# A change to a kernel

A Trainium2 kernel in raw Bass. Each change is traced through the code before it is run; then its result is given, and at the end why.

## The inputs

From the reference program:

~~~python
kernel_name = 'mk_decoder_postln_d1_seqx_r4_24ba00'
~~~

The reference program's inputs, by name, type and shape:

~~~text
x: float32 [8, 256, 256]
ctx_1024: float32 [8, 256, 256]
L0_attn_W_kv: float32 [256, 64]
L0_attn_g_kv: float32 [64]
L0_attn_W_kdec: float32 [64, 256]
L0_attn_W_vdec: float32 [64, 256]
L0_attn_W_q: float32 [256, 128]
L0_attn_W_qdec: float32 [128, 256]
L0_attn_W_krope: float32 [256, 512]
L0_attn_W_qrope: float32 [128, 512]
L0_attn_W_o: float32 [256, 256]
L0_xattn_W: float32 [256, 256]
L0_xattn_b: float32 [256]
L0_ffn_Wg: float32 [256, 8]
L0_ffn_bg: float32 [8]
L0_ffn_W1: float32 [8, 256, 1024]
L0_ffn_b1: float32 [8, 1024]
L0_ffn_W2: float32 [8, 1024, 256]
L0_ffn_b2: float32 [8, 256]
~~~

## The kernel

This version passes the check below. Parts that the changes do not touch are left out, as marked.

~~~python
import concourse.bass as bass
from concourse import mybir
from collections import Counter
from contextlib import ExitStack
F32 = mybir.dt.float32
F16 = mybir.dt.float16
BF16 = mybir.dt.bfloat16
I32 = mybir.dt.int32
ACT = mybir.ActivationFunctionType
ALU = mybir.AluOpType
AX = mybir.AxisListType
P = 128
B, T, D = 8, 256, 256
TT = T // P
DC = D // P
H = 16
HD = D // H
RD = 32
QK = 64
KVR, QR = 64, 128
E, F = 8, 1024
EW = 2 * D * F // P
PIECE = F
PIECES = EW // PIECE
EARLY = 4
FC = F // P
NT = B * TT
TOK = B * T
N_TILES = (2 * TOK + E * (P - 1)) // P
ROWS = TOK + P
W_SCALE = 64.0
RMS_EPS, LN_EPS = 1e-6, 1e-5
SELF_SCALE = float(HD + RD) ** -0.5
CROSS_SCALE = float(HD) ** -0.5
C_COS = 0
C_SIN = C_COS + T
C_ID = C_SIN + T
C_REV = C_ID + P
C_CNT = C_REV + E
C_LT = C_CNT + NT
C_TILE = C_LT + E * E
C_LANE = C_TILE + N_TILES
C_TOK1 = C_LANE + P
C_DUMMY = C_TOK1 + NT
C_EP = C_DUMMY + 1
C_E16 = C_EP + E
C_RP = C_E16 + E
C_ALL = C_RP + 1
M_QUERY = 0
M_KEY = M_QUERY + P
M_HALF = M_KEY + P
M_UP = M_HALF + 2 * P
M_ALL = M_UP + P
UNITS = {
# ... lines 55 to 67 left out
TENSOR_ORDER = """
# ... lines 69 to 95 left out
SCALAR_ORDER = """
# ... lines 97 to 117 left out
VECTOR_ORDER = """
# ... lines 119 to 137 left out
GPSIMD_ORDER = """
# ... lines 139 to 147 left out
SYNC_ORDER = """
# ... lines 149 to 159 left out
SCORE_PAIRS = """
# ... lines 161 to 164 left out
SWAPS = 4
LAST = [(0, 2), (2, 6), (6, 10), (10, 14), (14, 16)]
SEEN, FIRST = 5, 11
GATE = [(0, 0, SEEN * TT), (1, SEEN * TT, NT)]
LATE = [(5, 0), (5, 1), (5, 2), (5, 3), (6, 0), (6, 1), (4, 0), (4, 1), (4, 2), (4, 3), (7, 3), (6, 2), (6, 3), (7, 0), (7, 1), (7, 2)]
def pairs_in_turn():
    uses = [x for x in order(TENSOR_ORDER) if x[0] in ("self_max", "cross_max", "stack", "self_exp", "cross_exp")]
    return {use: int(bit) for use, bit in zip(uses, SCORE_PAIRS.replace("\n", ""))}
def order(text):
    for token in text.split():
        name, batch = token.split(".")
        unit, k = (name, 0) if name in UNITS else (name[:-1], int(name[-1]))
        yield UNITS[unit], k, int(batch)
def decoder_layer(nc, x, ctx_in, w_kv, g_kv, w_q, wq_content, wq_rope, wk_content, wk_rope, wv, wo, wx,
                  x_by_feature, xb, wg, bg, w_exp, b1t, b2, table, masks, out, x2_rows, acc_rows):
    stack = ExitStack()
    with stack:
        def sb(name, shape, dt=F32):
            return stack.enter_context(nc.sbuf_tensor(name, shape, dt))
        def sem(name):
            return stack.enter_context(nc.semaphore(name))
        tab = sb("tab", [P, C_ALL])
        ident = tab[:, C_ID:C_ID + P]
# ... lines 188 to 194 left out
        W_KV, W_Q, W_QR = 0, DC * KVR, DC * (KVR + QR)
        W_KR = W_QR + H * RD
        W_QC = W_KR + DC * H * RD
        W_KC = W_QC + H * HD
        W_V = W_KC + H * HD
        W_ALL = W_V + D
# ... lines 201 to 209 left out
        EW2, W2_AT = 2 * EW, 2 * DC * F
        w_sb = sb("w_sb", [P, E * EW2], F16)
        tail = w_sb[:, EARLY * EW2:E * EW2].bitcast(F32)
        def piece_parts(e, j):
            if j < DC:
                return [w_sb[:, bass.ds(e * EW2 + (a * DC * F + j * F), F)] for a in range(2)]
            at = e * EW2 + (W2_AT + (j - DC) * 2 * PIECE)
            both = w_sb[:, bass.ds(at, 2 * PIECE)].rearrange("p (f a d) -> p f a d", a=2, d=D)
            return [both[:, :, a, :] for a in range(2)]
        def staged(stage, j):
            return stage if j < DC else stage.rearrange("p (f d) -> p f d", d=D)
# ... lines 221 to 280 left out
        slot_w = sb("slot_w", [P, N_TILES])
        slot_t = [sb(f"slot_t{i}", [P, N_TILES]) for i in range(3)]
# ... lines 283 to 287 left out
        xg = [x_sb[:, i, :] for i in range(2)]
        xparts = xT[0][:, :].bitcast(F16).rearrange("p (u k c t) -> p u k c t", u=2, k=2, c=DC)
        xh = [xparts[:, i, 0, :, :] for i in range(2)]
        xl = [xparts[:, i, 1, :, :] for i in range(2)]
        act = probs[:, 0:4, :].rearrange("p a n -> p (a n)").rearrange("p (u f t) -> p u f t", u=2, f=FC)
        ah = wp[:, 0:2 * FC * P].rearrange("p (u f t) -> p u f t", u=2, f=FC)
        al = wp[:, 2 * FC * P:4 * FC * P].rearrange("p (u f t) -> p u f t", u=2, f=FC)
        yb = [x1[:, i, :] for i in range(2)]
        fin = w_sb[:, 0:NT * D * 2].bitcast(F32).rearrange("p (t d) -> p t d", d=D)
        fsmall = x2T[:, :, :].rearrange("p c t -> p (c t)")
        fst = fsmall[:, 0:NT * 6].rearrange("p (t s) -> p t s", s=6)
        fmv = fsmall[:, NT * 6:NT * 8].rearrange("p (t s) -> p t s", s=2)
        frs, fnb = fsmall[:, NT * 8:NT * 9], fsmall[:, NT * 9:NT * 10]
        W_RAW = [[(W_KV, W_QR, P)], [(W_QR, W_QC, P)], [(W_QC, W_KC, P), (W_KC, W_ALL, KVR)]]
        raw_xc, raw_cont = tail[:, 11264:11264 + W_QC], tail[:, 8192:8192 + W_ALL - W_QC]
        raw_masks = probs[:, :, :].rearrange("p a n -> p (a n)")[:, 0:M_ALL]
        ps_p = [stack.enter_context(nc.psum_tensor(f"scores{i}", [P, 2, 512], F32)) for i in range(2)]
        ps_x = [stack.enter_context(nc.psum_tensor(f"bank{i}", [P, 512], F32)) for i in range(4)]
        bank = [ps_p[i][:, j, :] for i in range(2) for j in range(2)] + [a[:, :] for a in ps_x]
        pair = pairs_in_turn()
        ps_kvT, ps_v = ps_x[1], ps_x[3]
        ps_ct = [ps_x[i] for i in (2, 3)]
        ps_rank = [ps_x[3], bank[1]]
        ps_slots = [ps_x[3][:, 0:2 * P], bank[1][:, T:T + 2 * P]]
        ps_fin = [ps_x[3], bank[1]]
        ps_kv, ps_q = ps_x[1], ps_x[1]
        ps_qk = [ps_x[i] for i in (2, 1)]
        ps_max = [ps_x[i] for i in (0, 2)]
        ps_o = [[ps_x[i] for i in (0, 2)], [ps_x[i] for i in (1, 0)]]
# ... lines 317 to 357 left out
        pe_xc, a_xc = sem("pe_stacks_transposed"), sem("stacks_ready")
        v_x2 = sem("x2_ready")
        x2_st = [sem(f"x2_stored{i}") for i in range(2)]
        pe_x2T, a_x2T = sem("pe_x2_transposed"), sem("x2T_ready")
        pe_lg, v_lg = sem("pe_logits"), sem("logits_ready")
        v_var0, p_rs0 = sem("kv_variance_ready"), sem("kv_root_ready")
        v_var = [sem(f"variance_ready{i}") for i in range(2)]
        p_rs = [sem(f"inverse_root_ready{i}") for i in range(2)]
        v_varf, p_rsf = sem("final_variance_ready"), sem("final_root_ready")
        v_ch = sem("vector_chain")
        b2_ld = sem("b2_loaded")
        v_rl, a_re, v_m, v_ms = sem("shifted_logits"), sem("gate_exp"), sem("choices_ready"), sem("choices_summed")
        pe_rank, v_key, v_oh, a_oh, pe_slot = sem("pe_ranks"), sem("slots_known"), sem("onehots_ready"), sem("slot_values_ready"), sem("pe_slots")
        v_S, v_sel, pe_fin = sem("slots_kept"), sem("tiles_selected"), sem("pe_slot_table")
        v_te, v_rows = sem("tile_experts_ready"), sem("slot_rows_ready")
        g_ld = [sem(f"slots_gathered{i}") for i in range(2)]
        pe_ft, a_xh, v_xl = sem("pe_slots_transposed"), sem("slots_high"), sem("slots_low")
        pe_h, a_g = sem("pe_hidden"), sem("hidden_act")
        v_ah, v_al = sem("hidden_high"), sem("hidden_low")
        pe_y, v_yt, v_y = sem("pe_expert_out"), sem("expert_biased"), sem("expert_weighted")
        sc_st = sem("scatter_added")
        f_ld = [sem(f"sums_loaded{i}") for i in range(len(LAST))]
        v_nb, v_f, a_f, f_st = sem("final_shift_ready"), sem("final_ready"), sem("final_ready_scalar"), sem("out_stored")
        def raw(at, n, rows=P):
            return raw_xc[0:rows, at:at + n] if at < W_QC else raw_cont[0:rows, at - W_QC:at - W_QC + n]
# ... lines 383 to 406 left out
        def piece(k, b):
            n = 4 * b + k
            stage = (wstage_early, wstage_late)[n >= EARLY * PIECES][k % 2]
            e, j = divmod(n, PIECES) if n < EARLY * PIECES else LATE[n - EARLY * PIECES]
            return n, stage, (n // 2 + 1) * 16, e, j
        block = stack.enter_context(nc.Block())
        @block.sync
        def _(sp):
            for u, k, b in order(SYNC_ORDER):
# ... lines 416 to 421 left out
                elif u == "load_constants":
                    for dst, src in const_loads[k]:
                        sp.dma_start(dst, src).then_inc((r_ld + [t_ld, c_ld])[k], 16)
                    if k == 4:
                        sp.wait_ge(c_ms, 1)
                        sp.dma_start(x2_rows[TOK:ROWS, :], oP[0][:, 0, :]).then_inc(z_st, 16)
                        sp.dma_start(acc_rows[TOK:ROWS, :], oP[0][:, 0, :]).then_inc(z_st, 16)
                elif u == "move_rope":
                    sp.wait_ge(p_qkl, b * 4 + k // 2 + 1)
# ... lines 431 to 456 left out
                        sp.wait_ge(w_lo[k % 2], n // 2)
                    if n >= EARLY * PIECES and k % 2:
                        sp.wait_ge(pe_qk, B * 4)
                        sp.wait_ge(pe_ct, B * 2)
                        sp.wait_ge(pe_v, B)
                    sp.dma_start(stage.unsqueeze(1), w_pieces[:, e * PIECES + j:e * PIECES + j + 1, :]).then_inc(w_ld[k % 2], 16)
            sp.wait_ge(pe_n1[0], B)
            sp.wait_ge(pe_n1[1], B)
            sp.dma_start(b2_sb, b2.rearrange("e d -> (e d)").partition_broadcast(P)).then_inc(b2_ld, 16)
            sp.wait_ge(sc_st, 16 * N_TILES)
            for k, (t0, t1) in enumerate(LAST):
                sp.dma_start(fin[:, t0:t1, :], acc_st_rows[:, t0:t1, :]).then_inc(f_ld[k], 16)
            for k, (t0, t1) in enumerate(LAST):
                sp.wait_ge(a_f, k + 1)
                if k == len(LAST) - 1:
                    sp.wait_ge(v_f, 1)
                sp.dma_start(out_rows[:, t0:t1, :], fin[:, t0:t1, :]).then_inc(f_st, 16)
            sp.wait_ge(f_st, 16 * len(LAST))
        @block.gpsimd
        def _(pool):
            nc.gpsimd.memset(minus_half[:, :], -0.5)
            nc.gpsimd.memset(oP[0][:, 0, :], 0.0)
            nc.gpsimd.memset(x1s[:, :, :, 3 * HD:], 0.0)
            nc.gpsimd.memset(cs[:, :, :, 3 * HD:], 0.0)
            nc.gpsimd.memset(v_sb[:, :, :, :], 1.0)
            nc.gpsimd.memset(c_sb[:, :, :, :], 1.0).then_inc(c_ms, 1)
            def gather(n):
                if n >= 2:
                    pool.wait_ge(pe_ft, n - 1)
                nc.gpsimd.indirect_dma_start(
                    out=xg[n % 2], out_offset=None, in_=x2_rows[0:SEEN * T, :] if n < FIRST else x2_rows[:, :],
                    in_offset=bass.IndirectOffsetOnAxis(ap=slot_row[:, n:n + 1], axis=0)).then_inc(g_ld[n % 2], 16)
            def inverse_root(value, have, n, done):
                pool.wait_ge(have, n)
                nc.gpsimd.tensor_tensor(value, value, minus_half[:, 0:value.shape[1]], ALU.pow).then_inc(done, 1)
            for u, k, b in order(GPSIMD_ORDER):
                if u == "split_low":
                    n, stage, _, e, j = piece(k, b)
                    pool.wait_ge(w_hi, n + 1)
                    hi, lo = piece_parts(e, j)
                    raw_piece = staged(stage, j)
                    nc.gpsimd.tensor_scalar(raw_piece, raw_piece, W_SCALE, None, ALU.mult).then_inc(p_ws, 1)
                    pool.wait_ge(p_ws, n // 2 + 1)
                    nc.gpsimd.tensor_tensor(lo, raw_piece, hi, ALU.subtract).then_inc(w_lo[k % 2], 1)
                elif u == "x_low":
                    pool.wait_ge(a_xT, b + 1)
                    nc.gpsimd.tensor_tensor(xTl[b % 2], x_sb[:, :, :], xTh[b % 2], ALU.subtract).then_inc(p_xT, 1)
                elif u == "latents_root":
                    inverse_root(rs[:, :], v_var0, b + 1, p_rs0)
                elif u == "rotate":
                    if b == 0 and k == 0:
                        pool.wait_ge(t_ld, 32)
                    pool.wait_ge(v_sw, b * 4 + k + 1)
                    nc.gpsimd.tensor_tensor(
                        swap[k][:, :, :], swap[k][:, :, :],
                        tab[:, C_SIN:C_SIN + T].unsqueeze(1).broadcast_to([P, 2, T]), ALU.mult).then_inc(p_sin, 1)
                elif u == "add":
                    pool.wait_ge(p_sin, b * 4 + k + 1)
                    nc.gpsimd.tensor_tensor(rope[:, k, :, :], rope[:, k, :, :], swap[k][:, :, :], ALU.add).then_inc(p_qk, 1)
                elif u == "low":
                    pool.wait_ge(a_qkh, b * 4 + k + 1)
                    nc.gpsimd.tensor_tensor(rope16[:, k, 1, :], rope[:, k, :, :].rearrange("p a t -> p (a t)"), rope16[:, k, 0, :],
                                            ALU.subtract).then_inc(p_qkl, 1)
                elif u == "self_root":
                    inverse_root(rstd[0][:, :], v_var[0], b + 1, p_rs[0])
                elif u == "cross_root":
                    inverse_root(rstd[1][:, :], v_var[1], b + 1, p_rs[1])
                elif u == "self_scale":
                    pool.wait_ge(v_x1, b + 1)
                    pool.wait_ge(a_x1h, b + 1)
                    nc.gpsimd.tensor_tensor(
                        x1s[:, :, :, HD:2 * HD].rearrange("p t h d -> p (t h) d"),
                        x1[:, :, :].rearrange("p t (h d) -> p (t h) d", d=HD),
                        x1s[:, :, :, 0:HD].rearrange("p t h d -> p (t h) d"), ALU.subtract).then_inc(p_x1l, 1)
                elif u == "context":
                    pool.wait_ge(a_ch, b + 1)
                    nc.gpsimd.tensor_tensor(
                        cs[:, :, :, 2 * HD:3 * HD].rearrange("p t h d -> p (t h) d"),
                        ctx_raw[:, :, :].rearrange("p t (h d) -> p (t h) d", d=HD),
                        cs[:, :, :, 0:HD].rearrange("p t h d -> p (t h) d"), ALU.subtract).then_inc(p_cl, 1)
                elif u == "gather_first":
                    pool.wait_ge(v_rows, 1)
                    pool.wait_ge(x2_st[0], 32 * SEEN)
                    pool.wait_ge(z_st, 32)
                    gather(0)
                    gather(1)
                elif u == "keep":
                    if b == 0:
                        pool.wait_ge(c_ld, 16 * len(const_loads[4]))
                    pool.wait_ge(v_x1, b + 1)
                    if b:
                        pool.wait_ge(v_r[1], b)
                    nc.gpsimd.tensor_tensor(x1_prev[:, :, :], x1[:, :, :], xb_sb[:, :].unsqueeze(1).broadcast_to([P, TT, D]),
                                            ALU.add).then_inc(p_prev, 1)
            def scatter(n):
                pool.wait_ge(v_y, n + 1)
                if n:
                    pool.wait_ge(sc_st, 16 * n)
                nc.gpsimd.indirect_dma_start(
                    out=acc_rows[:, :], out_offset=bass.IndirectOffsetOnAxis(ap=slot_row[:, n:n + 1], axis=0),
                    in_=yb[n % 2], in_offset=None, compute_op=ALU.add).then_inc(sc_st, 16)
            AHEAD = 4
            pool.wait_ge(x2_st[1], 32 * (B - SEEN))
            for n in range(2, AHEAD):
                gather(n)
            for n in range(N_TILES):
                if n + AHEAD - 1 == FIRST:
                    pool.wait_ge(v_rows, 2)
                if n and n + AHEAD - 1 < N_TILES:
                    gather(n + AHEAD - 1)
                scatter(n)
            pool.wait_ge(sc_st, 16 * N_TILES)
            for k, (t0, t1) in enumerate(LAST):
                inverse_root(frs[:, t0:t1], v_varf, k + 1, p_rsf)
        @block.scalar
        def _(act_e):
            act_e.wait_ge(c_ms, 1)
            def by_head(a):
                return a.rearrange("p t (h d) -> p (t h) d", d=HD)
            def part(a, n):
                return a[:, :, :, n * HD:(n + 1) * HD].rearrange("p t h d -> p (t h) d")
            def slots_high(n, u, source):
                act_e.wait_ge(pe_ft, n + 1)
                nc.scalar.activation(xh[u].rearrange("p c t -> p (c t)"), source[:, 0:D], ACT.Copy).then_inc(a_xh, 1)
            def gate_exp(g, t0, t1):
                act_e.wait_ge(v_rl, g + 1)
                nc.scalar.activation(exps[:, t0:t1, :], shift[:, t0:t1, :], ACT.Exp).then_inc(a_re, 1)
            def gate_values(t):
                act_e.wait_ge(v_oh, t + 1)
                nc.scalar.activation(oh_vals[:, t % 2, :, 0, :], oh_row[:, t % 2, :, :], ACT.Identity,
                                     scale=tab[:, C_TOK1 + t:C_TOK1 + t + 1])
                for c in range(2):
                    last = nc.scalar.activation(oh_vals[:, t % 2, c, 1, :], oh_row[:, t % 2, c, :], ACT.Identity,
                                                scale=rs1[:, 4 + c, t:t + 1])
                last.then_inc(a_oh, 1)
            done = Counter()
            for u, k, b in order(SCALAR_ORDER):
                if u == "projections_high":
                    act_e.wait_ge(r_ld[k], 16 * len(const_loads[k]))
                    for at, end, rows in W_RAW[k]:
                        last = nc.scalar.activation(wph[0:rows, at:end], raw(at, end - at, rows), ACT.Copy, scale=W_SCALE)
# ... lines 598 to 603 left out
                elif u == "content":
                    act_e.wait_ge(pe_ct, b * 2 + k + 1)
                    if b:
                        for i in range(4 * k, 4 * k + 4):
                            act_e.wait_ge(c_mv[i], b * 16)
                    nc.scalar.activation(cont16[:, k, 0, :], ps_ct[k][:, :], ACT.Copy, scale=1.0 / W_SCALE).then_inc(a_ct, 1)
                elif u == "kv_squares":
                    act_e.wait_ge(pe_qkv, b + 1)
# ... lines 612 to 616 left out
                elif u == "q_latents":
                    act_e.wait_ge(pe_qkv, b + 1)
                    if b:
                        act_e.wait_ge(pe_qk, b * 4)
                        act_e.wait_ge(pe_ct, b * 2)
                    nc.scalar.activation(qch[:, :], ps_q[:, 128:128 + T], ACT.Copy, scale=1.0 / W_SCALE).then_inc(a_qc, 1)
                elif u == "values":
                    act_e.wait_ge(pe_v, b + 1)
                    if b:
                        act_e.wait_ge(pe_pv[0], b * 4)
                    nc.scalar.activation(part(v_sb, 0), ps_v[:, :].rearrange("p (s d) -> p s d", d=HD), ACT.Copy,
                                         scale=1.0 / W_SCALE).then_inc(a_v, 1)
                elif u == "cast":
                    act_e.wait_ge(p_qk, b * 4 + k + 1)
# ... lines 631 to 674 left out
                elif u == "split_high":
# ... lines 676 to 694 left out
                    if n >= EARLY * PIECES + 15:
                        act_e.wait_ge(pe_pv[1], B * 4)
                    nc.scalar.activation(piece_parts(e, j)[0], staged(stage, j), ACT.Copy, scale=W_SCALE).then_inc(w_hi, 1)
                elif u in ("self_pv", "cross_pv"):
                    a = 0 if u == "self_pv" else 1
# ... lines 700 to 726 left out
            def hidden(n, u, e, half):
                act_e.wait_ge(pe_h, n * 2 + half + 1)
                for f in range(4 * half, 4 * half + 4):
                    last = nc.scalar.activation(
                        act[:, u, f, :], bank[2 + 2 * u + half][:, (f % 4) * P:(f % 4 + 1) * P], ACT.Gelu,
                        bias=b1_sb[:, bass.ds(e * FC + f, 1)], scale=1.0 / W_SCALE)
                last.then_inc(a_g, 1)
            def tile(n, u, split, following=True):
                e = act_e.value_load(tile_e[0:1, bass.ds(n, 1)], min_val=0, max_val=E - 1)
                if split is not None:
                    act_e.wait_ge(v_al, split)
                hidden(n, u, e, 0)
                if following:
                    slots_high(n + 1, 1 - u, bank[0])
                hidden(n, u, e, 1)
# ... lines 742 to 744 left out
                if n in (2, 3, 4):
                    gate_values(GATE[1][1] + 2 * (n - 2))
                    gate_values(GATE[1][1] + 2 * (n - 2) + 1)
            act_e.wait_ge(v_te, 2)
            with act_e.Fori(0, (N_TILES - 2 - FIRST) // 2) as j:
                for u in range(2):
                    tile(j * 2 + FIRST + u, (1 + u) % 2, j * 4 + 2 * u + 2 * (FIRST - 1))
            tile(N_TILES - 2, 1, 2 * (N_TILES - 3))
            tile(N_TILES - 1, 0, 2 * (N_TILES - 2), False)
            for k, (t0, t1) in enumerate(LAST):
                act_e.wait_ge(v_nb, k + 1)
                for t in range(t0, t1 - (k == len(LAST) - 1)):
                    last = nc.scalar.activation(fin[:, t, :], fin[:, t, :], ACT.Identity, bias=fnb[:, t:t + 1], scale=frs[:, t:t + 1])
                last.then_inc(a_f, 1)
        @block.vector
        def _(dve):
            chain = {"n": 0}
            def link(ins, plain=False):
                chain["n"] += 1
                ins.then_inc(v_ch, 1)
                dve.wait_ge(v_ch, chain["n"])
                if plain:
                    nc.vector.memset(spare[:, 0:1], 0.0)
# ... lines 768 to 771 left out
            def layer_norm(x, a):
                for t in range(TT):
                    last = nc.vector.bn_stats(stats[a][:, t, :], x[:, t, :])
                link(last, plain=True)
                for t in range(TT):
                    last = nc.vector.bn_aggr(mv[a][:, t, :], stats[a][:, t, :])
                link(last)
                nc.vector.tensor_scalar(rstd[a][:, :], mv[a][:, :, 1], LN_EPS, None, ALU.add).then_inc(v_var[a], 1)
            def layer_norm_scale(x, a, b, ready):
                dve.wait_ge(p_rs[a], b + 1)
                for t in range(TT):
                    last = nc.vector.tensor_scalar(x[:, t, :], x[:, t, :], mv[a][:, t, 0:1], rstd[a][:, t:t + 1],
                                                   ALU.subtract, ALU.mult)
                last.then_inc(ready, 1)
# ... lines 786 to 800 left out
            def max_transposed(a, b):
                dve.wait_ge(pe_mT[a], b + 1)
                if b:
                    dve.wait_ge(pe_t[a], b * (H // 2))
                nc.vector.tensor_copy(mT[a][:, :], ps_max[a][:, 0:T // 2].bitcast(BF16)).then_inc(v_mT[a], 1)
            def over_e(a):
                return a.unsqueeze(2).broadcast_to([P, a.shape[1], E])
            def low_slots(n, u, source):
                dve.wait_ge(a_xh, n + 1)
                nc.vector.tensor_tensor(xl[u].rearrange("p c t -> p (c t)"), source[:, 0:D],
                                        xh[u].rearrange("p c t -> p (c t)"), ALU.subtract).then_inc(v_xl, 1)
            def gate_shift(g, t0, t1):
                at = slice(t0, t1)
                link(nc.vector.tensor_reduce(rs1[:, 0, at], logits[:, at, :], axis=AX.X, op=ALU.max))
                nc.vector.tensor_tensor(shift[:, at, :], logits[:, at, :], over_e(rs1[:, 0, at]), ALU.subtract).then_inc(v_rl, 1)
            def gate_choose(g, t0, t1):
                at = slice(t0, t1)
                dve.wait_ge(a_re, g + 1)
# ... lines 819 to 837 left out
                link(nc.vector.tensor_tensor(rs1[:, 4:6, at], rs1[:, 2:4, at], rs1[:, 6:7, at].broadcast_to([P, 2, t1 - t0]), ALU.mult))
            def gate_slots(g, t0, t1):
                at, n = slice(t0, t1), t1 - t0
                dve.wait_ge(pe_rank, g + 1)
# ... lines 842 to 857 left out
            def gate_onehots(t):
                if t >= 2:
                    dve.wait_ge(pe_slot, 2 * (t - 1))
                lanes = tab[:, C_LANE:C_LANE + P].unsqueeze(1).broadcast_to([P, 2, P])
                for o, i in ((oh_lane, 2), (oh_row, 0)):
                    last = nc.vector.tensor_tensor(o[:, t % 2, :, :], lanes,
                                                   rs1[:, i:i + 2, t].unsqueeze(2).broadcast_to([P, 2, P]), ALU.is_equal)
                last.then_inc(v_oh, 1)
            def count_tiles(count, tiles, scratch):
                over = scratch[:, 0:E * NT].rearrange("p (e k) -> p e k", e=E)
                link(nc.vector.tensor_tensor(over, count[:, :].unsqueeze(2).broadcast_to([P, E, NT]),
                                             tab[:, C_CNT:C_CNT + NT].unsqueeze(1).broadcast_to([P, E, NT]), ALU.is_gt))
                link(nc.vector.tensor_reduce(tiles[:, :], over, axis=AX.X, op=ALU.add))
            def tiles_before(start, tiles, scratch):
                earlier = scratch[:, 0:E * E].rearrange("p (e k) -> p e k", e=E)
                link(nc.vector.tensor_tensor(earlier, tiles[:, :].unsqueeze(1).broadcast_to([P, E, E]),
                                             tab[:, C_LT:C_LT + E * E].rearrange("p (e k) -> p e k", e=E), ALU.mult))
                link(nc.vector.tensor_reduce(start[:, :], earlier, axis=AX.X, op=ALU.add))
            def tile_choice(i0, i1, start, tiles, scratch):
                n = i1 - i0
                nc.vector.tensor_scalar(slot_t[2][:, i0:i1], tab[:, C_TILE:C_TILE + n], own[:, 3:4], None, ALU.is_equal).then_inc(v_sel, 1)
                link(nc.vector.tensor_tensor(start[:, :], start[:, :], tiles[:, :], ALU.add))
                past = scratch[:, 0:n * E].rearrange("p (i e) -> p i e", e=E)
                link(nc.vector.tensor_tensor(past, tab[:, C_TILE:C_TILE + n].unsqueeze(2).broadcast_to([P, n, E]),
                                             start[:, :].unsqueeze(1).broadcast_to([P, n, E]), ALU.is_ge))
                link(nc.vector.tensor_reduce(slot_t[0][:, i0:i1], past, axis=AX.X, op=ALU.add))
                nc.vector.tensor_scalar(tile_e[:, i0:i1], slot_t[0][:, i0:i1], float(E - 1), None, ALU.min).then_inc(v_te, 1)
# ... lines 885 to 1059 left out
            def gate_late_rows():
                dve.wait_ge(pe_fin, 2)
                at, n = slice(FIRST, N_TILES), N_TILES - FIRST
                link(nc.vector.tensor_copy(slot_t[0][:, at], ps_fin[1][:, 0:n]))
                link(nc.vector.tensor_copy(slot_w[:, at], ps_fin[1][:, n:2 * n]))
                link(nc.vector.tensor_scalar(slot_t[1][:, at], slot_t[0][:, at], 0.0, tab[:, C_DUMMY:C_DUMMY + 1],
                                             ALU.is_equal, ALU.mult))
                link(nc.vector.tensor_tensor(slot_t[0][:, at], slot_t[0][:, at], slot_t[1][:, at], ALU.add))
                nc.vector.tensor_scalar(slot_row[:, at], slot_t[0][:, at], -1.0, None, ALU.add).then_inc(v_rows, 1)
            def split_hidden(n, u, half):
                dve.wait_ge(a_g, n * 2 + half + 1)
                at = slice(4 * half, 4 * half + 4)
                nc.vector.tensor_copy(ah[:, u, at, :], act[:, u, at, :]).then_inc(v_ah, 1)
                dve.wait_ge(v_ah, n * 2 + half + 1)
                nc.vector.tensor_tensor(al[:, u, at, :], act[:, u, at, :], ah[:, u, at, :], ALU.subtract).then_inc(v_al, 1)
            def weigh(n, u, after):
                e = dve.value_load(tile_e[0:1, bass.ds(n, 1)], min_val=0, max_val=E - 1)
                dve.wait_ge(pe_y, n + 1)
                if after is not None:
                    dve.wait_ge(sc_st, after)
                nc.vector.scalar_tensor_tensor(yb[u], bank[6 + u][:, 0:D], 1.0 / W_SCALE,
                                               b2_sb[:, bass.ds(e * D, D)], ALU.mult, ALU.add).then_inc(v_yt, 1)
                dve.wait_ge(v_yt, n * 2 + 1)
                nc.vector.scalar_tensor_tensor(yb[u], bank[6 + u][:, D:2 * D], 1.0 / W_SCALE, yb[u],
                                               ALU.mult, ALU.add).then_inc(v_yt, 1)
                dve.wait_ge(v_yt, n * 2 + 2)
                nc.vector.tensor_scalar(yb[u], yb[u], slot_w[:, bass.ds(n, 1)], None, ALU.mult).then_inc(v_y, 1)
            def tile(n, u, following=True):
                split_hidden(n, u, 0)
                if following:
                    low_slots(n + 1, 1 - u, bank[0])
                split_hidden(n, u, 1)
            dve.wait_ge(v_lg, B)
            gate_shift(*GATE[1])
            dve.wait_ge(v_te, 1)
            dve.wait_ge(v_rows, 1)
# ... lines 1096 to 1098 left out
            for n in range(FIRST):
# ... lines 1100 to 1109 left out
                elif n == 5:
                    dve.wait_ge(pe_slot, 2 * NT)
                    nc.vector.tensor_tensor(slots_all, ps_slots[1], slots_kept, ALU.add).then_inc(v_S, 1)
                elif n == 6:
# ... lines 1114 to 1116 left out
            with dve.Fori(0, (N_TILES - 2 - FIRST) // 2) as j:
                for u in range(2):
                    tile(j * 2 + FIRST + u, (1 + u) % 2)
                    weigh(j * 2 + FIRST - 1 + u, u % 2, (j * 2 + FIRST - 2 + u) * 16)
            tile(N_TILES - 2, 1)
            weigh(N_TILES - 3, 0, (N_TILES - 4) * 16)
            split_hidden(N_TILES - 1, 0, 0)
            weigh(N_TILES - 2, 1, (N_TILES - 3) * 16)
            split_hidden(N_TILES - 1, 0, 1)
            weigh(N_TILES - 1, 0, (N_TILES - 2) * 16)
            def last_shift(k):
                dve.wait_ge(p_rsf, k + 1)
                at = slice(*LAST[k])
                link(nc.vector.tensor_tensor(fnb[:, at], fmv[:, at, 0], frs[:, at], ALU.mult))
                nc.vector.tensor_scalar(fnb[:, at], fnb[:, at], -1.0, None, ALU.mult).then_inc(v_nb, 1)
            for k, (t0, t1) in enumerate(LAST):
                dve.wait_ge(f_ld[k], 16)
                for t in range(t0, t1):
                    last = nc.vector.bn_stats(fst[:, t, :], fin[:, t, :])
                link(last)
                for t in range(t0, t1):
                    last = nc.vector.bn_aggr(fmv[:, t, :], fst[:, t, :])
                link(last)
                nc.vector.tensor_scalar(frs[:, t0:t1], fmv[:, t0:t1, 1], LN_EPS, None, ALU.add).then_inc(v_varf, 1)
                if k:
                    last_shift(k - 1)
            last_shift(len(LAST) - 1)
            t = NT - 1
            nc.vector.tensor_scalar(fin[:, t, :], fin[:, t, :], fmv[:, t, 0:1], frs[:, t:t + 1], ALU.subtract, ALU.mult).then_inc(v_f, 1)
        @block.tensor
        def _(pe):
            mm = nc.tensor.matmul
            def three(o, lhs, rhs, first=True, final=True):
                mm(o, lhs[0], rhs[0], start=first, stop=False, skip_group_check=True)
                mm(o, lhs[0], rhs[1], start=False, stop=False, skip_group_check=True)
                return mm(o, lhs[1], rhs[0], start=False, stop=final, skip_group_check=True)
            def w_part(at, n, rows=P):
                return wph[0:rows, at:at + n], wpl[0:rows, at:at + n]
            def transpose_max(a, b):
                pe.wait_ge(v_nm[a], b + 1)
                out_b = ps_max[a][:, 0:T // 2].bitcast(BF16)
                for t in range(TT):
                    last = nc.tensor.transpose(out_b[:, t * P:(t + 1) * P], negm[a][:, t, :], ident_b[:, :])
                last.then_inc(pe_mT[a], 1)
            def weighted_values(g, values, causal):
                for k in range(TT):
                    for j in range(4):
                        h = 4 * g + j
                        o = ps_o[0 if causal else 1][g % 2][32 * j:32 * j + 32, :]
                        if k == 0 or not causal:
                            last = mm(o[:, 0:T], values[:, k, h, :], probs[:, g % 2 * 4 + j, k * T:(k + 1) * T],
                                      start=(k == 0), stop=(k == 1), skip_group_check=True)
                        else:
                            last = mm(o[:, P:T], values[:, k, h, :], probs[:, g % 2 * 4 + j, T:T + P],
                                      start=False, stop=True, skip_group_check=True)
                last.then_inc(pe_pv[0 if causal else 1], 1)
            def by_token(a):
                for t in range(TT):
                    for g in range(4):
                        last = nc.tensor.transpose(ps_tok[a][t][:, g * P:(g + 1) * P], oP[a][:, g, t * P:(t + 1) * P], ident)
                last.then_inc(pe_n1[a], 1)
            def back(a):
                for c in range(DC):
                    for t in range(TT):
                        last = nc.tensor.transpose(ps_back[a][:, c * T + t * P:c * T + (t + 1) * P],
                                                   o_tok[:, t, c * P:(c + 1) * P], ident)
                last.then_inc(pe_n2[a], 1)
            def project_heads(a, w):
                for t in range(TT):
                    for c in range(DC):
                        last = mm(ps_out[a][:, t * D:(t + 1) * D], oT[:, c, t * P:(t + 1) * P], w[:, c, :],
                                  start=(c == 0), stop=(c == DC - 1))
                last.then_inc(pe_w[a], 1)
            def self_max_part(h, part, b):
                hp, rows, s = h // 2, slice(QK * (h % 2), QK * (h % 2) + QK), ps_p[pair["self_max", h // 2, b]][:, h % 2, :]
                q, key = qk16[rows, hp, 0, 0:T], qk16[rows, hp, 0, T:2 * T]
                if part == 0:
                    return mm(s[:, 0:P], q[:, 0:P], key[:, 0:P], start=True, stop=False, skip_group_check=True)
                if part == 3:
                    return mm(s[:, P:3 * P], q[:, P:T], key[:, 0:T], start=False, stop=False, skip_group_check=True)
                at, half = (0, 2 * P)[part // 3], part % 3 - 1
                return mm(s[:, at + half * QK:at + P], half_b[rows, half, :], mask_b[rows, 0:P - half * QK],
                          start=False, stop=half == 1, skip_group_check=True)
# ... lines 1200 to 1215 left out
            def cross_exp_part(h, part, b):
                hp, r, t = h // 2, QK * (h % 2), part // 2
                rows, s = slice(r, r + QK), ps_p[pair["cross_exp", h // 2, b]][:, h % 2, t * T:(t + 1) * T]
                if part % 2 == 0:
                    return mm(s, xc[rows, hp, 1, t * P:(t + 1) * P], xc[rows, hp, 0, :], start=True, stop=False)
                return mm(s, ident_b[rows, r + hp:r + hp + 1].broadcast_to([QK, P]), mT[1][rows, :], start=False, stop=True)
            def cross_max_part(h, t, b):
                hp, rows = h // 2, slice(QK * (h % 2), QK * (h % 2) + QK)
                return mm(ps_p[pair["cross_max", h // 2, b]][:, h % 2, t * T:(t + 1) * T], xc[rows, hp, 0, t * P:(t + 1) * P], xc[rows, hp, 1, :],
                          start=True, stop=True)
            def gate_ranks(g, t0, t1):
                pe.wait_ge(v_m, g + 1)
                pe.wait_ge(v_ms, 1)
# ... lines 1229 to 1243 left out
            def gate_scatter(g, t, first, last=None):
                pe.wait_ge(a_oh, t + 1)
                for c in range(2):
                    mm(ps_slots[g], oh_lane[:, t % 2, c, :], oh_vals[:, t % 2, c, :, :].rearrange("p a l -> p (a l)"),
                       start=(t == first and c == 0), stop=(t == (last or first + 1) and c == 1)).then_inc(pe_slot, 1)
            def gate_table(g, slots, i0, i1):
                pe.wait_ge(v_S, SEEN + g)
                pe.wait_ge(v_sel, g + 1)
                for i in range(2):
                    last = mm(ps_fin[g][:, i * (i1 - i0):(i + 1) * (i1 - i0)], slots_of(slots, i), slot_t[2][:, i0:i1], start=True, stop=True)
                last.then_inc(pe_fin, 1)
            def slots_of(slots, i):
                return slots[:, i * P:(i + 1) * P]
            at, covered = Counter(), {}
            def once(semaphore, value):
                if value > covered.get(id(semaphore), 0):
                    covered[id(semaphore)] = value
                    pe.wait_ge(semaphore, value)
            held = [None, None]
            def slots_in(n, u, loaded, target):
                pe.wait_ge(g_ld[u], loaded)
                for c in range(DC):
                    last = nc.tensor.transpose(target[:, c * P:(c + 1) * P], xg[u][:, c * P:(c + 1) * P], ident)
                last.then_inc(pe_ft, 1)
            def pair_free(i):
                if held[i]:
                    once(*held[i])
            def bank0_free():
                once(v_n1[1], at["cross_norm"])
                once(v_r[1], at["cross_out"])
                once(a_o[1], at["cross_pv1"])
                once(a_n2[0], at["self_back"])
                once(v_mT[0], at["self_negate"])
                once(v_n1[0], at["self_norm"])
                once(v_r[0], at["self_out"])
                once(a_o[0], at["self_pv0"])
            def bank1_free():
                once(a_n2[1], at["cross_back"])
                once(v_n1[1], at["cross_norm"])
                once(a_o[1], at["cross_pv0"])
                once(v_xl, at["first_slots"])
                once(v_kvT, at["kv_transpose"])
                once(v_qc, at["latents"])
                once(v_sw, at["rope1"])
            def bank2_free():
                once(v_ct, at["content0"])
                once(v_mT[1], at["cross_negate"])
                once(v_sw, at["rope0"])
                once(v_n1[0], at["self_norm"])
                once(a_o[0], at["self_pv1"])
                once(a_x2T, at["x2_transpose"])
            def bank3_free():
                once(v_ct, at["content1"])
                once(v_rows, at["gate_first_table"])
                once(v_key, at["gate_ranks"])
                once(v_S, at["gate_scatter"])
                once(v_lg, at["logits"])
                once(a_v, at["values"])
# ... lines 1302 to 1505 left out
            def weights(e, at, n):
                return w_bytes[:, bass.ds(e + 2 * at, 2 * n)].bitcast(F16)
            def up(u, f, e):
                o = bank[2 + 2 * u + f // 4][:, (f % 4) * P:(f % 4 + 1) * P]
                for c in range(DC):
                    hi = weights(e, c * F + f * P, P)
                    lo = weights(e, DC * F + c * F + f * P, P)
                    mm(o, hi, xh[u][:, c, :], start=(c == 0), stop=False)
                    mm(o, hi, xl[u][:, c, :], start=False, stop=False)
                    last = mm(o, lo, xh[u][:, c, :], start=False, stop=(c == DC - 1))
                if f % 4 == 3:
                    last.then_inc(pe_h, 1)
            def down(u, f, e):
                at = W2_AT + f * 2 * D
                o = bank[6 + u]
                mm(o[:, 0:2 * D], ah[:, u, f, :], weights(e, at, 2 * D), start=(f == 0), stop=(f == FC - 1),
                   skip_group_check=True)
                last = mm(o[:, 0:D], al[:, u, f, :], weights(e, at, D), start=False, stop=(f == FC - 1),
                          skip_group_check=True)
                if f == FC - 1:
                    last.then_inc(pe_y, 1)
            LAG = 4
            expert = [pe.alloc_register(f"expert_{name}") for name in ("before", "now", "next")]
            def load_expert(k, n):
                pe.reg_load(expert[k], tile_e[0:1, bass.ds(n, 1)])
            def shift_experts():
                pe.reg_mov(expert[0], expert[1])
                pe.reg_mov(expert[1], expert[2])
            def weights_at(k):
                return nc.tensor.snap(nc.tensor.snap(expert[k], min_val=0, max_val=E - 1) * (2 * EW2))
            def tile(n, u, act_read, loaded, out_read, first=False):
                before, now = None if first else weights_at(0), weights_at(1)
                pe.wait_ge(v_xl, n + 1)
                if act_read is not None:
                    pe.wait_ge(a_g, act_read)
                for f in range(FC + LAG):
                    if f < FC:
                        up(u, f, now)
                    if f == FC // 2 and loaded is not None:
                        slots_in(n + 1, 1 - u, loaded, bank[0])
                    if f == LAG and not first:
                        pe.wait_ge(v_al, n * 2 - 1)
                        if out_read is not None:
                            pe.wait_ge(v_y, out_read)
                    if f == LAG + FC // 2 and not first:
                        pe.wait_ge(v_al, n * 2)
                    if f >= LAG and not first:
                        down(1 - u, f - LAG, before)
                    if f == FC + 1 and loaded is not None:
                        load_expert(2, n + 1)
                shift_experts()
# ... lines 1557 to 1574 left out
            N = N_TILES
            tile(N - 2, 1, 2 * (N - 3), 16 * ((N + 1) // 2), N - 4)
            tile(N - 1, 0, 2 * (N - 2), None, N - 3)
            last_at = weights_at(0)
            pe.wait_ge(v_y, N - 2)
            for half in range(2):
                pe.wait_ge(v_al, 2 * N - 1 + half)
                for f in range(4 * half, 4 * half + 4):
                    down(0, f, last_at)
def _table():
    import numpy as np
    t = np.zeros((P, C_ALL), np.float32)
    lane = np.arange(P)
    inv = 1.0 / 10000.0 ** (np.arange(0, RD, 2, dtype=np.float32) / RD)
    freqs = np.outer(np.arange(T, dtype=np.float32), inv).astype(np.float32)
    r = lane % RD
    i = r % (RD // 2)
    sign = np.where(r < RD // 2, -1.0, 1.0)
    t[:, C_COS:C_COS + T] = np.cos(freqs).T[i] / W_SCALE
    t[:, C_SIN:C_SIN + T] = np.sin(freqs).T[i] * sign[:, None] / W_SCALE
    t[:, C_ID:C_ID + P] = np.eye(P)
    t[:, C_REV:C_REV + E] = E - np.arange(E)
    t[:, C_CNT:C_CNT + NT] = P * np.arange(NT)
    t[:, C_LT:C_LT + E * E] = (np.arange(E)[None, :] < np.arange(E)[:, None]).reshape(-1)
    t[:, C_TILE:C_TILE + N_TILES] = np.arange(N_TILES)
    t[:, C_LANE:C_LANE + P] = lane
    t[:, C_TOK1:C_TOK1 + NT] = P * np.arange(NT)[None, :] + lane[:, None] + 1
    t[:, C_DUMMY] = TOK + 1 + lane
    t[:, C_EP:C_EP + E] = np.arange(E)[None, :] == lane[:, None] // NT
    t[:, C_E16:C_E16 + E] = NT * np.arange(E)
    t[:, C_RP] = lane % NT
    return t
def _masks():
    import numpy as np
    t = np.zeros((P, M_ALL), np.float32)
    lane = np.arange(P)
    row = lane % QK
    t[:, M_QUERY:M_QUERY + P] = np.where(lane[None, :] > row[:, None], -1e30, 0.0)
    t[:, M_KEY:M_KEY + P] = np.where(row[:, None] + QK > lane[None, :], -1e30, 0.0)
    for a in range(2):
        t[:, M_HALF + a * P:M_HALF + (a + 1) * P] = lane[None, :] == row[:, None] + a * QK
    t[:, M_UP:M_UP + P] = lane[:, None] < lane[None, :]
    return t
def kernel(**inputs):
# ... lines 1619 to 1634 left out
    aps = [nc.dram_tensor(k, v.shape, F32, kind="ExternalInput").ap() for k, v in arrays.items()]
    out = nc.dram_tensor("out", (B, T, D), F32, kind="ExternalOutput").ap()
    x2_rows = nc.dram_tensor("x2_rows", (ROWS, D), F32, kind="Internal").ap()
    acc_rows = nc.dram_tensor("acc_rows", (ROWS, D), F32, kind="Internal").ap()
# ... lines 1639 to 1641 left out
~~~

## The check

Each version is built for the chip and then run in the instruction-level simulator with its race detector on. The run must end, and the outputs must be finite and agree with the reference within bounds. A version can fail by a data race, a semaphore race, a deadlock, NaN or inf, wrong values, a read of memory that it has not written, or a refusal by the build. The simulator fills memory that was never written with NaN and refuses most reads of bytes that still belong to an earlier tile.

## Change 1, to the kernel above

~~~diff
--- before.py
+++ after.py
@@ -294,6 +294,9 @@
         al = wp[:, 2 * FC * P:4 * FC * P].rearrange("p (u f t) -> p u f t", u=2, f=FC)
         yb = [x1[:, i, :] for i in range(2)]
         fin = w_sb[:, 0:NT * D * 2].bitcast(F32).rearrange("p (t d) -> p t d", d=D)
+        own_lane = w_sb[:, EW2:EW2 + 2 * NT].bitcast(F32)
+        onehot_last = w_sb[:, EW2 + 2 * NT:EW2 + 2 * NT + TOK].rearrange("p (t l) -> p t l", l=P)
+        y_high, y_low = [w_sb[:, EW2 + 2 * NT + TOK + i * D:EW2 + 2 * NT + TOK + (i + 1) * D] for i in range(2)]
         fsmall = x2T[:, :, :].rearrange("p c t -> p (c t)")
         fst = fsmall[:, 0:NT * 6].rearrange("p (t s) -> p t s", s=6)
         fmv = fsmall[:, NT * 6:NT * 8].rearrange("p (t s) -> p t s", s=2)
@@ -304,6 +307,7 @@
         ps_p = [stack.enter_context(nc.psum_tensor(f"scores{i}", [P, 2, 512], F32)) for i in range(2)]
         ps_x = [stack.enter_context(nc.psum_tensor(f"bank{i}", [P, 512], F32)) for i in range(4)]
         bank = [ps_p[i][:, j, :] for i in range(2) for j in range(2)] + [a[:, :] for a in ps_x]
+        sums = [bank[i][:, a * D:(a + 1) * D] for i in (0, 1, 4, 5, 2, 3, 7, 6) for a in range(2)]
         pair = pairs_in_turn()
         ps_kvT, ps_v = ps_x[1], ps_x[3]
         ps_ct = [ps_x[i] for i in (2, 3)]
@@ -364,6 +368,7 @@
         v_var = [sem(f"variance_ready{i}") for i in range(2)]
         p_rs = [sem(f"inverse_root_ready{i}") for i in range(2)]
         v_varf, p_rsf = sem("final_variance_ready"), sem("final_root_ready")
+        p_own, p_last, v_last, pe_sum = sem("last_lanes_known"), sem("last_onehots_ready"), sem("last_output_split"), sem("pe_sums")
         v_ch = sem("vector_chain")
         b2_ld = sem("b2_loaded")
         v_rl, a_re, v_m, v_ms = sem("shifted_logits"), sem("gate_exp"), sem("choices_ready"), sem("choices_summed")
@@ -463,7 +468,7 @@
             sp.wait_ge(pe_n1[0], B)
             sp.wait_ge(pe_n1[1], B)
             sp.dma_start(b2_sb, b2.rearrange("e d -> (e d)").partition_broadcast(P)).then_inc(b2_ld, 16)
-            sp.wait_ge(sc_st, 16 * N_TILES)
+            sp.wait_ge(sc_st, 16 * (N_TILES - 1))
             for k, (t0, t1) in enumerate(LAST):
                 sp.dma_start(fin[:, t0:t1, :], acc_st_rows[:, t0:t1, :]).then_inc(f_ld[k], 16)
             for k, (t0, t1) in enumerate(LAST):
@@ -559,13 +564,20 @@
             pool.wait_ge(x2_st[1], 32 * (B - SEEN))
             for n in range(2, AHEAD):
                 gather(n)
-            for n in range(N_TILES):
+            for n in range(N_TILES - 1):
                 if n + AHEAD - 1 == FIRST:
                     pool.wait_ge(v_rows, 2)
                 if n and n + AHEAD - 1 < N_TILES:
                     gather(n + AHEAD - 1)
                 scatter(n)
-            pool.wait_ge(sc_st, 16 * N_TILES)
+                if n == N_TILES - 4:
+                    nc.gpsimd.tensor_scalar(own_lane, tab[:, C_CNT:C_CNT + NT], -1.0, slot_t[0][:, N_TILES - 1:N_TILES],
+                                            ALU.mult, ALU.add).then_inc(p_own, 1)
+                    pool.wait_ge(p_own, 1)
+                    for t in range(NT):
+                        last = nc.gpsimd.tensor_scalar(onehot_last[:, t, :], tab[:, C_LANE:C_LANE + P], 1.0, own_lane[:, t:t + 1],
+                                                       ALU.add, ALU.is_equal)
+                    last.then_inc(p_last, 1)
             for k, (t0, t1) in enumerate(LAST):
                 inverse_root(frs[:, t0:t1], v_varf, k + 1, p_rsf)
         @block.scalar
@@ -754,7 +766,7 @@
             for k, (t0, t1) in enumerate(LAST):
                 act_e.wait_ge(v_nb, k + 1)
                 for t in range(t0, t1 - (k == len(LAST) - 1)):
-                    last = nc.scalar.activation(fin[:, t, :], fin[:, t, :], ACT.Identity, bias=fnb[:, t:t + 1], scale=frs[:, t:t + 1])
+                    last = nc.scalar.activation(fin[:, t, :], sums[t], ACT.Identity, bias=fnb[:, t:t + 1], scale=frs[:, t:t + 1])
                 last.then_inc(a_f, 1)
         @block.vector
         def _(dve):
@@ -1072,7 +1084,7 @@
                 nc.vector.tensor_copy(ah[:, u, at, :], act[:, u, at, :]).then_inc(v_ah, 1)
                 dve.wait_ge(v_ah, n * 2 + half + 1)
                 nc.vector.tensor_tensor(al[:, u, at, :], act[:, u, at, :], ah[:, u, at, :], ALU.subtract).then_inc(v_al, 1)
-            def weigh(n, u, after):
+            def weigh(n, u, after, final=False):
                 e = dve.value_load(tile_e[0:1, bass.ds(n, 1)], min_val=0, max_val=E - 1)
                 dve.wait_ge(pe_y, n + 1)
                 if after is not None:
@@ -1083,7 +1095,12 @@
                 nc.vector.scalar_tensor_tensor(yb[u], bank[6 + u][:, D:2 * D], 1.0 / W_SCALE, yb[u],
                                                ALU.mult, ALU.add).then_inc(v_yt, 1)
                 dve.wait_ge(v_yt, n * 2 + 2)
-                nc.vector.tensor_scalar(yb[u], yb[u], slot_w[:, bass.ds(n, 1)], None, ALU.mult).then_inc(v_y, 1)
+                if final:
+                    nc.vector.tensor_scalar(y_high, yb[u], slot_w[:, n:n + 1], None, ALU.mult).then_inc(v_last, 1)
+                    dve.wait_ge(v_last, 1)
+                    nc.vector.scalar_tensor_tensor(y_low, yb[u], slot_w[:, n:n + 1], y_high, ALU.mult, ALU.subtract).then_inc(v_last, 1)
+                else:
+                    nc.vector.tensor_scalar(yb[u], yb[u], slot_w[:, bass.ds(n, 1)], None, ALU.mult).then_inc(v_y, 1)
             def tile(n, u, following=True):
                 split_hidden(n, u, 0)
                 if following:
@@ -1123,16 +1140,15 @@
             split_hidden(N_TILES - 1, 0, 0)
             weigh(N_TILES - 2, 1, (N_TILES - 3) * 16)
             split_hidden(N_TILES - 1, 0, 1)
-            weigh(N_TILES - 1, 0, (N_TILES - 2) * 16)
+            weigh(N_TILES - 1, 0, (N_TILES - 2) * 16, True)
             def last_shift(k):
                 dve.wait_ge(p_rsf, k + 1)
                 at = slice(*LAST[k])
-                link(nc.vector.tensor_tensor(fnb[:, at], fmv[:, at, 0], frs[:, at], ALU.mult))
-                nc.vector.tensor_scalar(fnb[:, at], fnb[:, at], -1.0, None, ALU.mult).then_inc(v_nb, 1)
+                nc.vector.scalar_tensor_tensor(fnb[:, at], fmv[:, at, 0], -1.0, frs[:, at], ALU.mult, ALU.mult).then_inc(v_nb, 1)
             for k, (t0, t1) in enumerate(LAST):
-                dve.wait_ge(f_ld[k], 16)
+                dve.wait_ge(pe_sum, k + 1)
                 for t in range(t0, t1):
-                    last = nc.vector.bn_stats(fst[:, t, :], fin[:, t, :])
+                    last = nc.vector.bn_stats(fst[:, t, :], sums[t])
                 link(last)
                 for t in range(t0, t1):
                     last = nc.vector.bn_aggr(fmv[:, t, :], fst[:, t, :])
@@ -1142,7 +1158,7 @@
                     last_shift(k - 1)
             last_shift(len(LAST) - 1)
             t = NT - 1
-            nc.vector.tensor_scalar(fin[:, t, :], fin[:, t, :], fmv[:, t, 0:1], frs[:, t:t + 1], ALU.subtract, ALU.mult).then_inc(v_f, 1)
+            nc.vector.tensor_scalar(fin[:, t, :], sums[t], fmv[:, t, 0:1], frs[:, t:t + 1], ALU.subtract, ALU.mult).then_inc(v_f, 1)
         @block.tensor
         def _(pe):
             mm = nc.tensor.matmul
@@ -1581,6 +1597,17 @@
                 pe.wait_ge(v_al, 2 * N - 1 + half)
                 for f in range(4 * half, 4 * half + 4):
                     down(0, f, last_at)
+            pe.wait_ge(v_y, N - 1)
+            pe.wait_ge(p_last, 1)
+            for i, y in enumerate((y_high, y_low)):
+                pe.wait_ge(v_last, i + 1)
+                for t in range(NT):
+                    mm(sums[t], onehot_last[:, t, :], y, start=(i == 0 and t % 2 == 0), stop=False, skip_group_check=True)
+            for k, (t0, t1) in enumerate(LAST):
+                pe.wait_ge(f_ld[k], 16)
+                for t in range(t0, t1):
+                    last = mm(sums[t], ident, fin[:, t, :], start=False, stop=True, skip_group_check=True)
+                last.then_inc(pe_sum, 1)
 def _table():
     import numpy as np
     t = np.zeros((P, C_ALL), np.float32)
~~~

### Trace

1. Diff, in order.
 - Buffers: own_lane, onehot_last, y_high and y_low are views of w_sb.
 - sums: 16 half-bank PSUM views, two per bank, banks 0,1,4,5,2,3,7,6.
 - Semaphores added: p_own, p_last, v_last, pe_sum.
 - SP: the fin load waits for 16 * (N_TILES - 1).
 - Pool: 38 scatters; one-hots built at n == N_TILES - 4; the closing sc_st wait goes.
 - ACT: final activation reads sums[t].
 - DVE: the final weigh splits its output; last_shift fuses two ops; bn_stats and the last tensor_scalar read sums[t], behind pe_sum.
 - PE: one-hot matmuls, then identity matmuls of fin.

2. Sizes. N_TILES = 5112 // 128 = 39, NT = 16, EW2 = 8192 F16 columns. fin covers 0..8192, exactly expert 0. own_lane is 8192..8224 (16 fp32, byte 16384, aligned), onehot_last 8224..10272, y_high 10272..10528, y_low 10528..10784. All lie in expert 1 and are disjoint from fin. No SBUF is added.

3. Can PE still want expert 0 or 1 weights when they are overwritten? A token's two choices are different experts, so one expert has at most 2048 slots, or 16 tiles. Expert 0 and expert 1 both end by tile 32. The one-hots follow `scatter(35)`, whose `pool.wait_ge(v_y, n + 1)` is 36; v_y comes after pe_y 36 and PE runs in order, so every expert 1 read (tile 31 at the latest) is complete. y_high is written later still. fin is loaded after sc_st 608, reached only after v_y 38. With the register values that actually occur, nothing overlaps tile 38's reads.

4. Is slot_t[0][:, 38] final at n = 35? gate_late_rows writes it, a link waits, then slot_row increments v_rows. Pool waited `v_rows, 2` at n = 8. The call order against gate_late_tiles is left out. The printed tile_choice increments v_sel before it writes slot_t[0], and gate_late_rows waits for pe_fin 2, which needs v_sel 2; the row table therefore belongs after the tile choice, though the exact call lines are unseen.

5. One-hot values. slot_t[0] is token + 1. own_lane[t] = -128t + token + 1, and the test is lane + 1 == own_lane[t], so token = 128t + lane. Trips: t = 0 gives token + 1; t = 7 subtracts 896; t = 15 subtracts 1920. A dummy is 2049 + p, which at t = 15 gives 129 + p, above the largest lane + 1 = 128. Empty slots therefore select nothing. Their y is finite, since they gather the zeroed rows, and 0 times finite adds no NaN.

6. Pool operands are all SBUF, one immediate plus one [P,1] scalar, with F16 or F32 outputs. own_lane is read after `pool.wait_ge(p_own, 1)`. Sixteen one-hot ops carry one increment on the last; each core works in order on its own partitions and completion joins all eight, so p_last covers all.

7. Counts. v_y reaches 38 because the final weigh does not increment it: PE waits N - 1 = 38, and scatter 37 waits 38. sc_st ends at 608; weigh(38) waits 592, which covers scatter 36, the last user of yb[0]. gather(38) is issued at n = 35, so shortening the loop to 38 trips loses no gather. v_last is 1 after y_high and 2 after y_low. f_ld, pe_sum, v_varf, p_rsf, v_nb and a_f each serve five groups. No circular wait: fin loading needs v_y 38, PE needs fin, DVE needs PE.

8. Bank reuse by sums.
 - Bank 0 held tile 38's transposes, read by ACT then DVE before v_xl 39, waited for in tile(38).
 - Bank 1's gate tables were read by DVE long before that v_xl.
 - Banks 4,5 (tile 37) and 2,3 (tile 38) are read by ACT before a_g 78; v_al 78 follows it and PE waits for that.
 - Bank 7 is covered by v_y 38.
 - Bank 6 was read by both v_yt ops, complete before y_high; `pe.wait_ge(v_last, i + 1)` precedes every sum matmul.

9. Accumulation bits. start is set for i == 0 and even t only. At t = 0 bank 0's bits clear and columns 0..255 are written; t = 1 without start finds clear bits and overwrites 256..511. The same holds through t = 14, 15 in bank 6. y_low and the fp32 identity product add. This is the legal first-only use of first_mm in the Trainium skill's "PSUM — Partial Sum Buffer". M = 128 covers all quadrants, and 256 columns stay inside a bank.

10. Values. y_high rounds to F16 and y_low keeps the remainder; y_high is read after v_last 1. The one-hot product is exact, and ident @ fin adds scatters 0..37 with whatever acc_rows held. Tile 38 is therefore counted once. Within one tile of one expert no token repeats.

11. Final stage. LAST groups are whole banks: 0; 1,4; 5,2; 3,7; 6. While PE fills group k + 1, DVE and ACT read other banks. PE reads fin before pe_sum, and ACT's overwrite follows through v_nb. DVE's bn_stats of group k ends before v_nb. Dropping the link in last_shift is harmless: one op now produces fnb, its fmv input is linked and frs came through p_rsf.

12. What of bank 6 at the end? ACT reads sums[14] after v_nb 5, and DVE reads sums[15] straight after issuing that increment. No line orders the two, and both are bank 6, all partitions. The skill's PSUM page says reads against reads on one bank × quadrant also raise PSUM_COLLISION. This is a real chip hazard. The two reads touch disjoint bytes and write only fin[14] and fin[15], so it is no data conflict in the ordinary sense.

13. Do they coincide? v_nb 4 is issued just before last_shift(4), so ACT has four group-3 activations ahead, each about 0.4 µs. DVE has one tiny op and then one 256-element read of about 0.4 µs, which probably finishes before ACT reaches bank 6. A timed collision is unlikely; only a detector that demands order between two reads would object.

14. Removed waits. Pool's final sc_st wait stood ahead of only frs work, which is ordered by v_varf; SP still waits for the scatters. The old f_ld wait on DVE moves to PE, ahead of pe_sum. fsmall overlays x2T, whose reader PE is ahead of pe_sum in order.

15. Weighing: values, counts and storage reuse hold. The riskiest new access is the pair of bank 6 reads in step 12, which no line orders; disjoint read columns and the likely time gap make it probably harmless in the simulator. The riskiest write, onehot_last over expert 1, is closed by the v_y 36 wait and the 16-tile bound. A pass is forecast, with a bank conflict as the main alternative.

Verdict before the run: it passes the check (chance of passing: 79 in 100).

### Result

The version failed with a data race.

~~~text
PsumBankConflict: PSUM bank conflict (core 0): Activation READ(bank2) and the earlier DVE READ(bank2) both use PSUM bank 6, partitions 0-31, and nothing orders them: the earlier instruction is DVE instruction #1069 and engine Activation is only synchronized with DVE instructions through #1068.
Prior Instruction I-6057 : DVE TensorScalarPtr out=[dt.float32@w_sb_set+3840:[[32768, 128], [1, 256]]] in=[dt.float32@bank2_set+256:[[512, 128], [1, 256]], dt.float32@x2T_set+126:[[512, 128], [1, 1]], dt.float32@x2T_set+143:[[512, 128], [1, 1]]] op0=AluOpType.subtract reverse0=False op1=AluOpType.mult reverse1=False apply_transpose=False is_tensor_scalar_addr=False is_scalar_tensor_tensor=False is_tensor_tensor_scan=False negate_second_output=False  update:S[final_ready]++1
Current Instruction I-4049 : ACT Activation wait:S[final_shift_ready]>=5 out=[dt.float32@w_sb_set+3584:[[32768, 128], [1, 256]]] in=[dt.float32@bank2_set:[[512, 128], [1, 256]], dt.float32@x2T_set+158:[[512, 128], [1, 1]], dt.float32@x2T_set+142:[[512, 128], [1, 1]], 0] func=ActivationFunctionType.Identity  update:S[final_ready_scalar]++1
~~~

## Trying a fix

Step 12 found this pair: DVE #1069 (`sums[15]`, `bank2_set+256`) and the Activation of `sums[14]` behind `final_shift_ready` 5, both PSUM bank 6; ACT knows DVE only through #1068. A repair can order them; a DVE wait for `a_f` 5 does so in one line.

~~~diff
--- before.py
+++ after.py
@@ -1158,4 +1158,5 @@
                     last_shift(k - 1)
             last_shift(len(LAST) - 1)
+            dve.wait_ge(a_f, len(LAST))
             t = NT - 1
             nc.vector.tensor_scalar(fin[:, t, :], sums[t], fmv[:, t, 0:1], frs[:, t:t + 1], ALU.subtract, ALU.mult).then_inc(v_f, 1)
~~~

ACT's fifth `a_f` increment follows its read of `sums[14]`, so the DVE read of bank 6 now comes after it. ACT needs only `v_nb` 5, already issued by `last_shift`, so no cycle arises. In the other groups ACT's reads follow DVE's reads of the same banks through `v_nb`. What remains is a wrong value or a fault in the final stores, hidden until now; both look unlikely. Chance of passing: 91 in 100.

The patched version passed the check.

The run confirms that the wait closes the reported conflict and leaves no other that the check finds; the patched version was not run on a chip. The patch cures the fault. DVE's read of `sums[15]` now follows every final activation, so it gives up its overlap with ACT's group-3 reads in banks 3 and 7, which was allowed. An ACT wait for `v_f` before its last activation would order the pair too.

## Why change 1 failed

The deciding rule comes from the message and the Trainium skill's "PSUM — Partial Sum Buffer": two engines on one bank × quadrant need an order, even for two reads of disjoint columns. In the passing kernel the same split read `fin`, which is in SBUF. On a chip, the skill states that overlapping reads raise `PSUM_COLLISION` and mostly return wrong data. Whether these two would overlap in time was not run.

The trace in hindsight. Step 12 named the very pair, with its bank and the missing order, and cited the read-against-read rule. The false conclusion is in step 15, which rests on step 13. Step 13 weighed the chance of a timed collision and wrote that "only a detector that demands order between two reads would object", which is true, but it did not settle whether the check has such a detector. Step 15 then concluded that "disjoint read columns and the likely time gap make it probably harmless in the simulator", which is false. The check asks for a race detector, and its question is whether a wait orders the pair. `act_e.wait_ge(v_nb, k + 1)` at 5 is satisfied by the instruction before DVE's read, and ACT waits for no later increment. That settles it on every schedule.

The time estimate was also low: by the skill's figures an activation of 256 elements with two pointer operands takes 186 + 213 + 186, about 585 ns, against the 0.4 µs written. Step 12's "no data conflict in the ordinary sense" understates a rule that goes by bank × quadrant, under which colliding readers mostly get wrong data.

To carry over. When a change moves an operand from SBUF to PSUM, list every pair of engines that then touch the same bank × quadrant, reads against reads included, and require a wait that covers each pair; an estimated time gap or disjoint columns close nothing.
